# A change to a kernel

A Trainium2 kernel in raw Bass. Each change is traced through the code before it is run; then its result is given, and at the end why.

## The inputs

From the reference program:

~~~python
kernel_name = 'mk_gnn_resnorm_d4_gnn_r16_5ad15f'
~~~

The reference program's inputs, by name, type and shape:

~~~text
x: float32 [3125, 128]
src: int32 [103125]
dst: int32 [103125]
edge_weight: float32 [103125]
L0_gnn_Wq: float32 [128, 128]
L0_gnn_bq: float32 [128]
L0_gnn_Wk: float32 [128, 128]
L0_gnn_bk: float32 [128]
L0_gnn_Wv: float32 [128, 128]
L0_gnn_bv: float32 [128]
L0_gnn_Wo: float32 [128, 128]
L0_gnn_bo: float32 [128]
L0_gnn_ln1_g: float32 [128]
L0_gnn_ln1_b: float32 [128]
L0_gnn_W1: float32 [128, 512]
L0_gnn_b1: float32 [512]
L0_gnn_W2: float32 [512, 128]
L0_gnn_b2: float32 [128]
L0_gnn_ln2_g: float32 [128]
L0_gnn_ln2_b: float32 [128]
L1_gnn_W_self: float32 [2, 128, 128]
L1_gnn_b_self: float32 [2, 128]
L1_gnn_W_neigh: float32 [2, 128, 128]
L1_gnn_b_neigh: float32 [2, 128]
L1_gnn_layer_bias: float32 [2, 128]
L1_gnn_W_agg: float32 [128, 128]
L1_gnn_b_agg: float32 [128]
L2_gnn_W1l: float32 [128, 128]
L2_gnn_b1l: float32 [128]
L2_gnn_W1r: float32 [128, 128]
L2_gnn_b1r: float32 [128]
L2_gnn_a1: float32 [4, 32]
L2_gnn_c1: float32 [128]
L2_gnn_g1: float32 [128]
L2_gnn_be1: float32 [128]
L2_gnn_W2l: float32 [128, 128]
L2_gnn_b2l: float32 [128]
L2_gnn_W2r: float32 [128, 128]
L2_gnn_b2r: float32 [128]
L2_gnn_a2: float32 [4, 32]
L2_gnn_c2: float32 [128]
L2_gnn_g2: float32 [128]
L2_gnn_be2: float32 [128]
L2_gnn_W3l: float32 [128, 128]
L2_gnn_b3l: float32 [128]
L2_gnn_W3r: float32 [128, 128]
L2_gnn_b3r: float32 [128]
L2_gnn_a3: float32 [1, 128]
L2_gnn_c3: float32 [128]
L2_gnn_g3: float32 [128]
L2_gnn_be3: float32 [128]
L3_gnn_W: float32 [128, 128]
L3_gnn_b: float32 [128]
L3_gnn_gamma: float32 [128]
L3_gnn_beta: float32 [128]
~~~

## The kernel

This version passes the check below. Parts that the changes do not touch are left out, as marked.

~~~python
from contextlib import ExitStack
import concourse.bass as bass
import concourse.mybir as mybir
F32 = mybir.dt.float32
I32 = mybir.dt.int32
ALU = mybir.AluOpType
ACT = mybir.ActivationFunctionType
BF16 = mybir.dt.bfloat16
X_AXIS = mybir.AxisListType.X
P = 128
N_NODES = 3125
N_EDGES = 103125
D = 128
BLOCKS = -(-N_NODES // P)
GROUP = 4
WIDE = GROUP * D
# ... lines 17 to 33 left out
STEP_COLS = -(-STEPS // P)
# ... lines 35 to 81 left out
LOCALS = 8
# ... lines 83 to 89 left out
        self.sem, self.base = sem, 0
    def at(self, n):
        return n + self.base
    def advance(self, n):
        self.base += n
# ... lines 95 to 115 left out
        self.eng, self.count, self.n = eng, count, 0
# ... lines 117 to 182 left out
        (name, e, after, emit), g = self.ordered["tensor"][at]
# ... lines 184 to 188 left out
        for at in self.of_group[self.groups[-1]]:
# ... lines 190 to 200 left out
def grp(t, g, width=WIDE):
# ... lines 202 to 207 left out
def row_of_nodes(row):
    return row[:, :].rearrange("p (o d) -> p o d", o=1).to_broadcast([P, GROUP, D])
# ... lines 210 to 213 left out
def transpose_steps(B, name, src, dst, after):
    def turn(eng, g):
        for k in range(GROUP):
            c = g * WIDE + k * D
# ... lines 218 to 222 left out
def matmul_step(name, B, parts, after):
    def mm(eng, g):
        for k in range(GROUP):
            c = g * WIDE + k * D
# ... lines 227 to 231 left out
def add_row_step(name, dst, src, row, op, after):
    def f(eng, g):
        r = row[:, :].rearrange("p (o d) -> p o d", o=1).to_broadcast([P, GROUP, D])
        return eng.tensor_tensor(over_groups(grp(dst, g)), over_groups(grp(src, g)), r, op)
    return (name, "vector", after, f)
def add_step(name, dst, a, b, after, op=ALU.add):
    return (name, "vector", after, lambda eng, g: eng.tensor_tensor(grp(dst, g), grp(a, g), grp(b, g), op))
def scale_heads_step(name, dst, src, factor, heads, after):
    n = GROUP * heads
    def f(eng, g):
        s = grp(factor, g, n).rearrange("p (m o) -> p m o", o=1).to_broadcast([P, n, D // heads])
# ... lines 243 to 248 left out
def layernorm_steps(B, name, dst, src, after, gamma=None, beta=None):
    st, mv, rs = B.ln_stats, B.ln_mean_var, B.ln_rstd
    def stats(eng, g):
        for k in range(GROUP):
            ins = eng.bn_stats(st[:, bass.ds((g * GROUP + k) * 6, 6)], src[:, bass.ds(g * WIDE + k * D, D)])
# ... lines 254 to 260 left out
        return eng.activation(grp(rs, g, GROUP), var, ACT.Sqrt, bias=B.eps[:, 0:1])
    def inverse(eng, g):
        return eng.reciprocal(grp(rs, g, GROUP), grp(rs, g, GROUP))
    def block_of(g, k):
        return (bass.ds(g * WIDE + k * D, D), mv[:, bass.ds((g * GROUP + k) * 2, 1)],
# ... lines 266 to 316 left out
        self.B, self.tab, self.dst_f, self.step_f, self.ones = B, tab, dst_f, step_f, ones
# ... lines 318 to 325 left out
        self.before, self.after = B.sb(ctx, "before", [P, P]), B.sb(ctx, "after", [P, P])
# ... lines 327 to 352 left out
def sort_edges_if_needed(B, order):
    nc = B.nc
    tab, keys, counters, placed = order.tab, order.keys, order.counters, order.placed
    flag, before, after, edge_p, zero = order.flag, order.before, order.after, order.edge_p, order.zero
    token, wait_holder = B.count("sort_token").sem, B.count("sort_wait_holder").sem
    moved_in = [B.count(f"sort_moved{j}").sem for j in range(5)]
    with ExitStack() as ctx:
        row_i = B.sb(ctx, "row_i", [P, P], I32)
        row, same, part = (B.sb(ctx, n, [P, P]) for n in ("row", "same", "part"))
# ... lines 362 to 380 left out
        count_steps = [
            dma_step(lambda c: (row_i[:, :], chunk_of("dst", c).to_broadcast([P, P]))),
# ... lines 383 to 388 left out
            ("vector", 1, lambda e, c: e.tensor_scalar(same[:, :], row[:, :], key[:, 0:1], None, ALU.is_equal)),
            tt(part, same, before, ALU.mult), total_of(rank, part),
            tt(part, same, after, ALU.mult), total_of(later, part), total_of(total, same),
# ... lines 392 to 453 left out
class FirstQueries:
    def __init__(self, B, parts_ctx, ctx):
        w = {n: B.ins["L0_gnn_" + n] for n in ("Wq", "Wk", "Wv", "bq", "bk", "bv")}
        self.table = B.dram("kv", [NODES_PAD, 2 * D])
        self.q = q = B.sb(parts_ctx, "q", [P, GROUPS * WIDE], side="right")
        k_, v_, xt = (B.sb(ctx, n, [P, GROUPS * WIDE], side="right") for n in ("k", "v", "xt"))
# ... lines 460 to 462 left out
        before = "xt"
# ... lines 464 to 472 left out
def lay_out_edges(B, queries):
# ... lines 474 to 479 left out
    B.keys = B.dram("keys", [L + 2, 1])
    keys = B.keys.tensor
    flat = {"src": ins["src"], "dst": ins["dst"], "w": ins["edge_weight"]}
    with ExitStack() as ctx:
# ... lines 484 to 501 left out
        local = B.sb(ctx, "local", [P, STEP_COLS, P])
# ... lines 503 to 538 left out
        with nc.Block() as block:
# ... lines 540 to 572 left out
            def _(eng):
# ... lines 574 to 591 left out
                link(eng.tensor_tensor(
                    entered[:, :, :],
                    first_step[:, :].rearrange("p (o b) -> p o b", o=1).to_broadcast([P, STEP_COLS, BLOCKS - 1]),
                    step_f[:, :].rearrange("p (s o) -> p s o", o=1).to_broadcast([P, STEP_COLS, BLOCKS - 1]),
# ... lines 596 to 637 left out
        B.tab = tab
        with nc.Block() as block:
# ... lines 640 to 653 left out
            def _(eng):
                link = Chain(eng, ve)
                eng.tensor_copy(src_f[:, :, :], rows["src"][:, :, :])
                eng.tensor_copy(B.part[:, 0:1], step_f[:, 0:1])
                eng.tensor_scalar(B.part[:, 1:2], step_f[:, 0:1], -1.0, None, ALU.mult)
                eng.memset(B.part[:, 2:3], 1.0)
                base = base_f[:, :].rearrange("p (c o) -> p c o", o=1).to_broadcast([P, STEP_COLS, P])
                link(eng.tensor_tensor(local[:, :, :], rows["dst"][:, :, :], base, ALU.subtract))
                link(eng.tensor_scalar(local_b[:, :, :], local[:, :, :], -1.0, float(P), ALU.max, ALU.min))
                link(eng.tensor_scalar(local[:, :, :], local[:, :, :], -0.5, P - 0.5, ALU.max, ALU.min))
                link(eng.tensor_tensor(key[:, :, :], local[:, :, :], base, ALU.add))
# ... lines 665 to 668 left out
            def _(eng):
                eng.wait_ge(ve.sem, ve.at(3))
                for j, t in enumerate((src_f, local)):
# ... lines 672 to 686 left out
def one_hot(B, eng, dst, step):
    loc = B.edge_local[:, bass.ds(step, GROUP)].rearrange("p (k o) -> p k o", o=1).to_broadcast([P, GROUP, P])
    io = B.iota[:, :].rearrange("p (o n) -> p o n", o=1).to_broadcast([P, GROUP, P])
    return eng.tensor_tensor(dst, io, loc, ALU.is_equal)
# ... lines 691 to 695 left out
        self.B, self.eng = B, eng
# ... lines 697 to 702 left out
        return self.eng.snap(self.regs[at], min_val=0, max_val=(1 << 30) - 1)
# ... lines 704 to 717 left out
        self.lo, self.at, self.w = (B.sb(ctx, n, [P, A_PAD]) for n in ("adj_lo", "adj_at", "adj_w"))
# ... lines 719 to 723 left out
def lay_out_adjacency(B, A, free):
# ... lines 725 to 730 left out
    with ExitStack() as ctx:
# ... lines 732 to 748 left out
        at, lo, dst = (B.sb(ctx, n, [P, A_COLS, P]) for n in ("a_at", "a_lo", "a_dst"))
# ... lines 750 to 825 left out
        with nc.Block() as block:
# ... lines 827 to 836 left out
            def _(eng):
# ... lines 838 to 895 left out
                link(eng.tensor_tensor(dst[:, :, :], rows["dst"][:, :, :], window[:, :].rearrange(
                    "p (c o) -> p c o", o=1).to_broadcast([P, A_COLS, P]), ALU.subtract))
# ... lines 898 to 929 left out
def dot_scores_and_adjacency(B, A, table, heads, queries, logits, loads):
# ... lines 931 to 933 left out
    with ExitStack() as ctx:
        rows = B.sb(ctx, "rows", [P, RING_STEPS * width])
        local = B.sb(ctx, "local_ring", [P, LOCALS, WIDE], BF16)
        off = B.sb(ctx, "off", [P, 2, WIDE], BF16)
        hot_t = B.sb(ctx, "hot_t", [P, 2, WIDE])
        z = B.sb(ctx, "z", [P, 2, WIDE])
        lo = B.sb(ctx, "lo_hot", [P, A_HOTS, A_GROUP, P])
        at = B.sb(ctx, "at_hot", [P, A_HOTS, A_GROUP, SPAN])
# ... lines 942 to 944 left out
        local_in = [B.count(f"local{h}") for h in range(LOCALS // FETCHED)]
        index, off_made, hot_made, asked, zed = (B.count(n) for n in ("index", "off", "hot", "asked", "zed"))
# ... lines 947 to 954 left out
        with nc.Block() as block:
# ... lines 956 to 983 left out
            def _(eng):
# ... lines 985 to 987 left out
                def make_hot_t(n, slot, ring, landed_at):
                    eng.wait_ge(asked.sem, asked.at(1) + n)
                    eng.wait_ge(local_in[ring // FETCHED].sem, landed_at)
                    eng.activation(off[:, slot, :], local[:, ring, :], ACT.Square, bias=B.part[:, 1:2]).then_inc(off_made.sem, 1)
                    eng.wait_ge(off_made.sem, off_made.at(1) + n)
                    eng.activation(hot_t[:, slot, :], off[:, slot, :], ACT.Relu, bias=B.part[:, 2:3], scale=-1.0
                                   ).then_inc(hot_made.sem, 1)
                def fetch(n, slot):
                    eng.dma_start(local[:, slot:slot + FETCHED, :].rearrange("p k w -> p (k w)"),
                                  bass.AP(tensor=B.local_rows.tensor, offset=n * WIDE, ap=[[0, P], [1, FETCHED * WIDE]])
# ... lines 998 to 1040 left out
            def _(eng):
                eng.sem_inc(zed.sem, RING_GROUPS * 2)
                def make_adjacency_hots(n, slot):
                    eng.wait_ge(summed.sem, summed.at(A_PAIRS) + n * A_PAIRS)
                    for k in range(0, A_GROUP, 2):
                        ins = eng.tensor_tensor(at[:, slot, k:k + 2, :],
                                                A.iota[:, :].rearrange("p (o n) -> p o n", o=1).to_broadcast([P, 2, SPAN]),
                                                steps_of(A.at, n, k).to_broadcast([P, 2, SPAN]), ALU.is_equal)
                    ins.then_inc(hots.sem, 1)
                    for k in range(A_GROUP):
                        c = bass.ds(n * A_GROUP + k, 1)
                        ins = eng.tensor_scalar(lo[:, slot, k, :], B.iota[:, :], A.lo[:, c], A.w[:, c], ALU.is_equal, ALU.mult)
# ... lines 1053 to 1069 left out
            def _(eng):
# ... lines 1071 to 1077 left out
                with eng.Fori(0, RING_TURNS) as i:
                    for q in range(RING_GROUPS):
# ... lines 1080 to 1085 left out
                        eng.wait_ge(hot_made.sem, hot_made.at(1) + n)
                        eng.wait_ge(zed.sem, zed.at((RING_GROUPS - 1) * 2) + n * 2)
                        for k in range(GROUP):
                            at_block = blocks.block(fours[q % 2], k) * D
                            ins = eng.matmul(B.ps[:, (q % 2) * 512 + k * D:(q % 2) * 512 + (k + 1) * D],
                                             hot_t[:, q % 2, k * P:(k + 1) * P], queries[:, bass.ds(at_block, D)],
# ... lines 1092 to 1118 left out
        hot_made.advance(STEP_GROUPS + 1)
# ... lines 1120 to 1128 left out
def node_row_steps(B, name, dst, scratch, ones, per_node, after):
    def spread(eng, g):
        for k in range(GROUP):
            ins = eng.activation(scratch[:, g * WIDE + k * P:g * WIDE + (k + 1) * P], B.ident[:, :], ACT.Copy,
# ... lines 1133 to 1145 left out
    def __init__(self, B, ctx, side="left", groups=range(GROUPS)):
        self.B, self.groups = B, list(groups)
# ... lines 1148 to 1162 left out
def adjacency_pass(B, x, pieces, beside=None, then=None):
    nc = B.nc
    loaded, used = pieces.loaded, pieces.used
    with nc.Block() as block:
# ... lines 1167 to 1174 left out
        def _(eng):
            eng.matmul(B.bank(GROUPS - 1), B.zeros[:, 0:P], B.zeros[:, :], start=True, stop=True, skip_group_check=True)
            for n, (g, c) in enumerate(pieces.order):
                eng.wait_ge(loaded[n % RING].sem, loaded[n % RING].at(16 * (n // RING + 1)))
                for h in range(HI_PIECE):
                    b = c * HI_PIECE + h
                    ins = eng.matmul(B.ps[:, g * WIDE:g * WIDE + pieces.width(g) * P], x[:, b * D:(b + 1) * D],
# ... lines 1182 to 1201 left out
class BesideFirstPass:
# ... lines 1203 to 1208 left out
        self.B, self.turned, self.biases, self.loads = B, turned, biases, loads
# ... lines 1210 to 1219 left out
        self.both = B.sb(ctx, "both", [PORTIONS, PORTION])
# ... lines 1221 to 1228 left out
        B = self.B
# ... lines 1230 to 1243 left out
        B, ve, dma, stored = self.B, self.ve, self.dma, self.stored
# ... lines 1245 to 1267 left out
    def vector(self, eng):
        B, ve, dma, pe = self.B, self.ve, self.dma, self.pe
        kr, masks, flag, rows, both = self.kr, self.masks, self.flag, self.rows, self.both
# ... lines 1271 to 1279 left out
        eng.tensor_scalar(self.upper, B.iota[:, :], B.part[:, 0:1], None, ALU.is_ge)
# ... lines 1281 to 1283 left out
        head = kr[:, :, 1:2].to_broadcast([P, STEP_COLS, P])
        tail = kr[:, :, P:P + 1].to_broadcast([P, STEP_COLS, P])
        eng.tensor_tensor(flag[:, 0, :], kr[:, :, 0], kr[:, :, 1], ALU.is_equal)
        link(eng.tensor_tensor(flag[:, 1, :], kr[:, :, 1], kr[:, :, P], ALU.is_equal))
# ... lines 1288 to 1291 left out
        eng.tensor_tensor(masks[:, :, SAME_AT + 1:SAME_AT + P], kr[:, :, 2:P + 1], kr[:, :, 1:P], ALU.is_equal)
        link(eng.tensor_tensor(masks[:, :, FIRST01_AT:FIRST01_AT + P], here, head, ALU.is_equal))
# ... lines 1294 to 1305 left out
        link(eng.tensor_scalar(B.first_hot[:, 0, :], self.bank(2 * P, PORTIONS), B.part[:, 0:1], None, ALU.is_equal))
        link(eng.tensor_scalar(B.first_hot[:, 1, :], B.first_hot[:, 0, :], -1.0, 1.0, ALU.mult, ALU.add))
        eng.wait_ge(dma.sem, dma.at(16 * (STEP_COLS + 1)))
        go, through = self.flag_row[:, 0, :], self.flag_row[:, 1, :]
        each_head = both[:, :].rearrange("p (o s) -> p o s", o=1).to_broadcast([PORTIONS, MOST_HEADS, PORTION])
# ... lines 1311 to 1340 left out
def gat_pass(B, table, heads, att, xt, xl, own, w_r, b_r, make_end):
# ... lines 1342 to 1344 left out
    SUM_BANKS, ASK_BANK, TURN_BANK = 4, 4, 6
    HOTS, MIXES = 4, 4
# ... lines 1347 to 1349 left out
    with ExitStack() as ctx:
        rows = B.sb(ctx, "rows", [P, RING_PORTIONS, PORTION_GROUPS, GROUP * LINE])
        index = B.sb(ctx, "index", [P, RING_PORTIONS, PORTION], I32)
        local = B.sb(ctx, "local_ring", [P, LOCALS, WIDE], BF16)
        hot_t = B.sb(ctx, "hot_t", [P, HOTS, WIDE])
        z = B.sb(ctx, "z", [P, 2, WIDE])
        lg = B.sb(ctx, "logits", [P, RING_PORTIONS, P])
        hot = B.sb(ctx, "vhot", [P, MIXES, WIDE])
        mix = B.sb(ctx, "mix", [P, MIXES, WIDE])
        mask = B.sb(ctx, "mask", [P, RING_PORTIONS, MASK_WIDE])
        row_mask = B.sb(ctx, "row_mask", [1, RING_PORTIONS, ROW_WIDE])
        queries = B.sb(ctx, "xr", [P, GROUPS * WIDE])
# ... lines 1362 to 1373 left out
        local_in = [B.count(f"local{h}") for h in range(LOCALS // FETCHED)]
        masks_in = [B.count(f"masks{h}") for h in range(RING_PORTIONS)]
        asked_index, hot_made, asked, zed, reduced = (
            B.count("gat_" + n) for n in ("index", "hot", "asked", "zed", "reduced"))
        soft, turned, kept, stored = (B.count("gat_" + n) for n in ("soft", "turned", "kept", "stored"))
        hot_v, mixed, used, moved, blank = (B.count("gat_" + n) for n in ("hot_v", "mixed", "used", "moved", "blank"))
        wait_holder = B.count("wait_holder")
        picked = [B.count(f"gat_picked{half}") for half in range(2)]
        end = make_end(z[:, :, :].rearrange("p s w -> p (s w)"), hot)
        targets, of_nodes = (B.count("gat_" + n) for n in ("targets", "of_nodes"))
        NODE_OPS = 5
        def node_op(g, k):
            return g * NODE_OPS + k
        def run_portions(eng, emit):
            with eng.Fori(0, 1):
                emit(0, 0, 0, True, False)
            with eng.Fori(0, 1):
                emit(1, 1, 0, True, True)
            with eng.Fori(0, PORTIONS // RING_PORTIONS) as i:
                emit(i * RING_PORTIONS + 2, 2, i, True, True)
                emit(i * RING_PORTIONS + 3, 0, i + 1, True, True)
                emit(i * RING_PORTIONS + 4, 1, i + 1, True, True)
            emit(PORTIONS, 2, PORTIONS // RING_PORTIONS, False, True)
            emit(PORTIONS + 1, 0, PORTIONS // RING_PORTIONS + 1, False, False)
        def summed(p, q, ahead):
            if not isinstance(p, int):
                return True
            return 0 <= p * PORTION_GROUPS + q + ahead - BEHIND < STEP_GROUPS
        def turned_in(k):
            return B.bank(TURN_BANK + k % 2)
        def bank_after(four, shift, banks):
            return ((four // (1 << (shift + 2)) + banks) % SUM_BANKS).with_bounds(min_val=0, max_val=SUM_BANKS - 1) * 512
        def in_portion(t, q):
            return t.rearrange("p (h s) -> p s h", h=heads)[:, q * GROUP:(q + 1) * GROUP, :]
        def by_head(row):
            return row.rearrange("p (h s) -> p h s", h=heads)
        def mask_of(slot, at, n):
            return mask[0:R, slot, at:at + n]
        def row_of(slot, at, n):
            return row_mask[:, slot, at:at + n].rearrange("p (o s) -> p o s", o=1).to_broadcast([1, heads, n])
        def scan_row(slot, at):
            return row_mask[:, slot, at:at + heads * OPEN]
        def flat(t):
            return t[:, :, :].rearrange("p h s -> p (h s)")
        with nc.Block() as block:
            @block.gpsimd
            def _(eng):
                def portion(p, slot, turn, scored, weighed):
                    if not scored:
                        return
                    eng.wait_ge(asked_index.sem, asked_index.at(1) + p)
                    for q in range(PORTION_GROUPS):
                        eng.wait_ge(mixed.sem, mixed.at(1 + q) + p * PORTION_GROUPS)
                        eng.sem_inc(wait_holder.sem, 1)
# ... lines 1428 to 1438 left out
            def _(eng):
                eng.sem_inc(stored.sem, 16 * RING_PORTIONS)
                def fetch(n, ring):
                    if not (isinstance(n, int) and n < LOCALS):
                        eng.wait_ge(hot_made.sem, hot_made.at(FETCHED - LOCALS) + n)
                    eng.dma_start(local[:, ring:ring + FETCHED, :].rearrange("p k w -> p (k w)"),
                                  bass.AP(tensor=B.local_rows.tensor, offset=n * WIDE, ap=[[0, P], [1, FETCHED * WIDE]])
# ... lines 1446 to 1474 left out
            def _(eng):
                def ask(p, slot):
                    eng.activation(index[:, slot, :], B.edge_src[:, bass.ds(p * PORTION, PORTION)], ACT.Copy).then_inc(asked_index.sem, 1)
                def make_hot(v, m):
# ... lines 1479 to 1484 left out
                    eng.activation(hot[:, v % MIXES, :], hot[:, v % MIXES, :], ACT.Relu, bias=B.part[:, 2:3], scale=-4.0).then_inc(hot_v.sem, 1)
# ... lines 1486 to 1525 left out
                eng.wait_ge(blank.sem, blank.at(1))
                moved_blocks = [BlockRegisters(B, eng, PORTION_GROUPS) for h in range(RING_PORTIONS)]
                run_portions(eng, portion)
                last = (GROUPS - 1) % SUM_BANKS * 512
                eng.activation(B.sums[:, GROUPS * WIDE:(GROUPS + 1) * WIDE], B.ps[:, last:last + WIDE], ACT.Copy).then_inc(moved.sem, 1)
                for regs in moved_blocks:
                    regs.free()
                end.scalar(eng)
            @block.vector
            def _(eng):
                first_block = [eng.alloc_register(f"first{B.fresh()}") for h in range(RING_PORTIONS)]
                eng.memset(kept_max[:, :, :, :, :], 0.0)
                if R < P:
                    eng.memset(lg[:, :, :], 0.0)
                    eng.memset(carry_row[:, :, :], 0.0)
                    for t in (top, ex, total, run, scans):
                        eng.memset(t[:, :], 0.0)
                eng.memset(ones[:, :], 1.0)
                eng.memset(row_b[:, :, PORTION:OPEN], -BIG)
                eng.memset(row_f[:, :, 0:1], -BIG)
                eng.memset(sum_before[:, :], 0.0).then_inc(blank.sem, 1)
                eng.wait_ge(blank.sem, blank.at(1))
                eng.sem_inc(soft.sem, OPS)
                eng.sem_inc(zed.sem, 1)
# ... lines 1550 to 1556 stand in the diff
                    def link(ins):
                        soft_n[0] += 1
                        ins.then_inc(soft.sem, 1)
                        eng.wait_ge(soft.sem, soft.at(soft_n[0]) + p * OPS)
                    def turned_at(k):
                        eng.wait_ge(turned.sem, turned.at(k - TURNED) + p * TURNED)
                    def kept_at(k):
                        eng.wait_ge(kept.sem, kept.at(k - KEPT) + p * KEPT)
                    def scan_maxima():
                        kept_at(1)
                        eng.wait_ge(masks_in[other].sem, masks_in[other].at(16 * (heads + 1))
                                    + (turn if slot else turn - 1) * (16 * (heads + 1)))
                        reset = mask_of(other, RESET_AT, P + 1)
                        link(eng.tensor_tensor_scan(scans[0:R, 0:P], reset[:, 0:P], lt[0:R, :], -BIG, ALU.add, ALU.max))
                        link(eng.tensor_tensor_scan(backwards(scans[0:R, P:2 * P]), backwards(reset[:, 1:P + 1]),
                                                    backwards(scans[0:R, 0:P]), -BIG, ALU.add, ALU.max))
                    def take_ends():
                        turned_at(2)
                        bank = turned_in(1)
                        link(eng.tensor_copy(row_f[:, :, 1:OPEN], by_head(bank[0:1, 0:R])))
                        link(eng.tensor_copy(row_b[:, :, 0:PORTION], by_head(bank[0:1, P:P + R])))
                    def carry_maxima():
                        link(eng.tensor_tensor_scan(flat(open_f), scan_row(other, FWD_AT), flat(row_f), -BIG, ALU.add, ALU.max))
# ... lines 1580 to 1605 left out
                    def rescale():
# ... lines 1607 to 1616 left out
                        link(eng.tensor_tensor(sums, sums, scale[:, :].rearrange("p (h o) -> p h o", o=1).to_broadcast([P, heads, dim]),
                                               ALU.mult))
                    def add_totals():
                        link(eng.scalar_tensor_tensor(out=total[0:R, :], in0=mask_of(other, FIRST01_AT, P), scalar=carry[0:R, 2:3],
                                                      in1=run[0:R, :], op0=ALU.mult, op1=ALU.add))
                        assert soft_n[0] == OPS
                    def weigh(v, m, of):
                        eng.wait_ge(used.sem, used.at(1) + m)
                        weights = in_portion(alpha[:, :], v).rearrange("p s (h o) -> p s h o", o=1)
                        for k in range(0, GROUP, GROUP // 2):
                            half = slice(k, k + GROUP // 2)
                            ins = eng.tensor_tensor(over_groups(mix[:, v % MIXES, :])[:, half, :].rearrange("p k (h d) -> p k h d", h=heads),
                                                    lined(rows[:, of, v, :])[:, half, 0:D].rearrange("p k (h d) -> p k h d", h=heads),
                                                    weights[:, half, :, :].to_broadcast([P, GROUP // 2, heads, dim]), ALU.mult)
                        ins.then_inc(mixed.sem, 1)
                    early = {1: take_ends, 2: take_carry, 4: rescale}
                    late = (scan_maxima, carry_maxima, maxima, carry_sums, add_totals)
                    for q in range(PORTION_GROUPS):
                        n = p * PORTION_GROUPS + q
                        zz = z[:, q % 2, :]
                        if scored:
                            here = landed[slot * PORTION_GROUPS + q]
                            eng.wait_ge(asked.sem, asked.at(3) + n)
                            eng.wait_ge(here.sem, here.at(16 * GROUP) + turn * (16 * GROUP))
                            eng.tensor_tensor(over_groups(zz), over_groups(B.bank(ASK_BANK + q % 2)), lined(rows[:, slot, q, :])[:, :, 0:D], ALU.add).then_inc(zed.sem, 1)
                            eng.wait_ge(zed.sem, zed.at(2) + n)
                            a = att[:, :].rearrange("p (o d) -> p o d", o=1).to_broadcast([P, GROUP // 2, D])
                            for k in range(0, GROUP, GROUP // 2):
                                half = over_groups(zz)[:, k:k + GROUP // 2, :]
                                ins = eng.scalar_tensor_tensor(out=half, in0=half, scalar=0.0, in1=a, op0=ALU.max, op1=ALU.mult)
                            ins.then_inc(reduced.sem, 1)
                        if weighed and q in early:
                            early[q]()
                        if scored:
                            eng.wait_ge(reduced.sem, reduced.at(2 * q + 1) + p * SCORED)
                            eng.tensor_reduce(in_portion(lg[:, slot, 0:R], q), zz.rearrange("p (k h d) -> p k h d", k=GROUP, h=heads),
                                              X_AXIS, ALU.add).then_inc(reduced.sem, 1)
                        if scored and q == PORTION_GROUPS - 1:
                            eng.wait_ge(reduced.sem, reduced.at(2 * PORTION_GROUPS) + p * SCORED)
                            all_logits = lg[:, slot, 0:R].rearrange("p (h q k) -> p q k h", h=heads, k=GROUP)
                            linear = rows[:, slot, :, :].rearrange("p q (k c) -> p q k c", c=LINE)[:, :, :, D:D + heads]
                            eng.tensor_tensor(all_logits, all_logits, linear, ALU.add).then_inc(reduced.sem, 1)
                        if weighed and q < len(late):
                            late[q]()
                        if summed(p, q, 1):
                            back = 1 if q + 1 >= BEHIND - PORTION_GROUPS else 2
                            weigh((q + 1 - BEHIND) % PORTION_GROUPS, p * PORTION_GROUPS + (q + 1 - BEHIND), (slot - back) % RING_PORTIONS)
                        if weighed and q == 2:
                            scan_sums()
                        if scored:
                            at = (q + 3) % LOCALS
                            eng.wait_ge(asked.sem, asked.at(2) + n)
                            make_hot_t(n + 3, at, local_in[at // FETCHED].at(16 * ((q + 3) // LOCALS + 1)) + p * 16)
                def node_targets():
                    done = [0]
                    def link(ins):
                        done[0] += 1
                        ins.then_inc(of_nodes.sem, 1)
                        eng.wait_ge(of_nodes.sem, of_nodes.at(done[0]))
                    row = b_r[:, :].rearrange("p (o d) -> p o d", o=1).to_broadcast([P, GROUP, D])
                    a = att[:, :].rearrange("p (o d) -> p o d", o=1).to_broadcast([P, GROUP, D])
                    for g in range(GROUPS):
                        x, zz = grp(queries, g), z[:, g % 2, :]
                        eng.wait_ge(targets.sem, targets.at(g + 1))
                        link(eng.tensor_tensor(over_groups(x), over_groups(B.bank(ASK_BANK + g % 4)), row, ALU.add))
                        link(eng.tensor_tensor(over_groups(zz), over_groups(x), row_part(xl, g), ALU.add))
                        link(eng.scalar_tensor_tensor(out=over_groups(zz), in0=over_groups(zz), scalar=0.0, in1=a, op0=ALU.max, op1=ALU.mult))
                        mine = grp(own, g, GROUP * heads)
                        link(eng.tensor_reduce(mine, zz.rearrange("p (m d) -> p m d", d=dim), X_AXIS, ALU.add))
                        mine = mine.rearrange("p (k h) -> p k h", h=heads)
                        link(eng.tensor_tensor(mine, mine, linear_part(xl, g, heads), ALU.add))
                    assert done[0] == NODE_OPS * GROUPS
                node_targets()
                for n in range(3):
                    make_hot_t(n, n, local_in[0].at(16))
                run_portions(eng, portion)
                for r in first_block:
                    eng.free_register(r)
                eng.wait_ge(moved.sem, moved.at(STEP_GROUPS + 3))
                end.vector(eng)
            @block.tensor
            def _(eng):
                eng.sem_inc(asked.sem, 2)
                eng.sem_inc(used.sem, MIXES)
                eng.sem_inc(moved.sem, 2)
                for g in range(GROUPS):
                    if g >= 4:
                        eng.wait_ge(of_nodes.sem, of_nodes.at(node_op(g - 4, 1)))
                    for k in range(GROUP):
                        c = g * WIDE + k * D
                        ins = eng.matmul(B.bank(ASK_BANK + g % 4)[:, k * D:(k + 1) * D], xt[:, c:c + D], w_r[:, :], start=True, stop=True)
                    ins.then_inc(targets.sem, 1)
                for b in range(SUM_BANKS):
                    eng.matmul(B.bank(b), B.zeros[:, 0:P], B.zeros[:, :], start=True, stop=True, skip_group_check=True)
                blocks = BlockRegisters(B, eng, RING_PORTIONS * PORTION_GROUPS)
                def ask(n, slot, four):
                    at = (ASK_BANK + slot % 2) * 512
                    eng.wait_ge(hot_made.sem, hot_made.at(1) + n)
                    for k in range(GROUP):
                        at_block = blocks.block(four, k) * D
                        ins = eng.matmul(B.ps[:, at + k * D:at + (k + 1) * D], hot_t[:, slot, k * P:(k + 1) * P],
                                         queries[:, bass.ds(at_block, D)], start=True, stop=True)
                    ins.then_inc(asked.sem, 1)
                def portion(p, slot, turn, scored, weighed):
# ... lines 1721 to 1724 left out
                    def turn_logits():
                        at = (TURN_BANK + 0 % 2) * 512
                        eng.wait_ge(reduced.sem, reduced.at(0) + p * SCORED)
                        eng.transpose(B.ps[:, at:at + P], lg[:, (slot - 1) % RING_PORTIONS, :], B.ident[:, :]).then_inc(turned.sem, 1)
                    def turn_ends():
                        at = (TURN_BANK + 1 % 2) * 512
# ... lines 1731 to 1733 left out
                    def turn_carry():
                        at = (TURN_BANK + 2 % 2) * 512
# ... lines 1736 to 1738 left out
                    def turn_weights():
                        at = (TURN_BANK + 3 % 2) * 512
# ... lines 1741 to 1743 left out
                    def turn_sums():
                        at = (TURN_BANK + 4 % 2) * 512
# ... lines 1746 to 1749 left out
                    def turn_totals():
                        at = (TURN_BANK + 5 % 2) * 512
# ... lines 1752 to 1776 left out
                    for q in range(PORTION_GROUPS):
# ... lines 1778 to 1784 left out
                        if scored:
                            eng.wait_ge(zed.sem, zed.at(1) + n)
                            ask(n + 1, (q + 1) % HOTS, next_of[q])
# ... lines 1788 to 1792 left out
                eng.wait_ge(blank.sem, blank.at(1))
                with eng.Fori(0, 1):
                    ask(0, 0, blocks.load(0, 1, 0)[0])
                run_portions(eng, portion)
                blocks.free()
                end.tensor(eng)
        for t in range(RING_PORTIONS):
            turns = len(range(t, PORTIONS, RING_PORTIONS))
            masks_in[t].advance(16 * (heads + 1) * turns)
            for q in range(PORTION_GROUPS):
                landed[t * PORTION_GROUPS + q].advance(16 * GROUP * turns)
        for h, c in enumerate(local_in):
            c.advance(16 * len(range(h * FETCHED, ASKED_FOR, LOCALS)))
        asked_index.advance(PORTIONS + 2)
        hot_made.advance(ASKED_FOR)
        asked.advance(STEP_GROUPS + 3)
        zed.advance(STEP_GROUPS + 1)
        reduced.advance(SCORED * PORTIONS)
        soft.advance(OPS * (PORTIONS + 1))
        turned.advance(TURNED * PORTIONS)
        kept.advance(KEPT * PORTIONS)
        stored.advance(16 * (RING_PORTIONS + PORTIONS))
        hot_v.advance(2 * STEP_GROUPS)
        mixed.advance(STEP_GROUPS + RING_PORTIONS * PORTION_GROUPS)
        used.advance(STEP_GROUPS + MIXES)
        moved.advance(STEP_GROUPS + 3)
        blank.advance(1)
        end.done()
        targets.advance(GROUPS)
        of_nodes.advance(NODE_OPS * GROUPS)
class LastWeights:
    LINKS = 11
    def __init__(self, B, ctx, heads, own):
        self.B, self.heads, self.own = B, heads, own
        self.we, self.ws, self.top, self.tot, self.new = (
            B.sb(ctx, n, [P, BLOCKS_PAD * heads]) for n in ("we", "ws", "top", "tot", "new"))
        self.none = B.sb(ctx, "none", [P, BLOCKS_PAD])
        self.picked = [B.count(f"gat_picked{half}") for half in range(2)]
        self.small, self.exps = B.count("gat_small"), B.count("gat_exps")
    def sync(self, eng):
        pass
    def tensor(self, eng):
        pass
    def scalar(self, eng):
        eng.wait_ge(self.small.sem, self.small.at(6))
        eng.activation(self.we[:, :], self.we[:, :], ACT.Exp)
        eng.activation(self.ws[:, :], self.ws[:, :], ACT.Exp).then_inc(self.exps.sem, 1)
    def vector(self, eng):
        B, heads, own = self.B, self.heads, self.own
        we, ws, top, tot, new, none = self.we, self.ws, self.top, self.tot, self.new, self.none
        link = Chain(eng, self.small)
        def by_node(t):
            return t[:, :].rearrange("p (b h) -> p b h", h=heads)
        eng.tensor_scalar(none[:, :], B.degree[:, :], 0.5, -BIG, ALU.is_lt, ALU.mult)
        for half, (lo, hi) in enumerate(((0, HALVES[0][1] * GROUP), (HALVES[1][0] * GROUP, BLOCKS))):
            eng.wait_ge(self.picked[half].sem, self.picked[half].at(16 * (hi - lo)))
            has = B.has_edges[:, lo:hi].rearrange("p (b o) -> p b o", o=1).to_broadcast([P, hi - lo, heads])
            eng.tensor_tensor(B.extra_sums[:, lo:hi, 0:heads], B.got[:, lo:hi, 0, 0:heads], has, ALU.mult)
            link(eng.tensor_tensor(B.extra_sums[:, lo:hi, heads:2 * heads], B.got[:, lo:hi, 1, 0:heads], has, ALU.mult))
        link(eng.tensor_tensor(by_node(top), extras(B, heads, 2 * heads),
                               none[:, :].rearrange("p (b o) -> p b o", o=1).to_broadcast([P, BLOCKS_PAD, heads]), ALU.add))
# ... lines 1854 to 1868 left out
class NextTable:
    SMALL = 9
    def __init__(self, B, scratch, products, wt, following, heads, own, next_heads, xl, h, table):
        self.B, self.wt, self.following, self.heads, self.own, self.xl, self.h, self.table = B, wt, following, heads, own, xl, h, table
# ... lines 1873 to 1895 left out
        B, wt, h, heads, place = self.B, self.wt, self.h, self.heads, self.place
# ... lines 1897 to 1916 left out
        eng.activation(grp(self.h, g), self.B.bank(g), ACT.Relu, scale=self.wt["g_col"][:, 0:1], bias=self.wt["be_col"][:, 0:1]
                       ).then_inc(self.kept.sem, 1)
    def vector(self, eng):
        B, wt, following, heads, own, xl, h = self.B, self.wt, self.following, self.heads, self.own, self.xl, self.h
# ... lines 1921 to 1937 left out
        def smalls(half, lo, hi):
# ... lines 1939 to 1941 left out
            has = B.has_edges[:, lo:last].rearrange("p (b o) -> p b o", o=1).to_broadcast([P, last - lo, heads])
# ... lines 1943 to 1945 left out
            link(eng.tensor_tensor(by_block(top, lo, hi), B.extra_sums[:, lo:hi, heads:2 * heads],
                                   none[:, lo:hi].rearrange("p (b o) -> p b o", o=1).to_broadcast([P, hi - lo, heads]), ALU.add))
# ... lines 1948 to 1954 left out
            link(eng.tensor_tensor(w[:, :, at], w[:, :, at], tot[:, at].rearrange("p (o n) -> p o n", o=1).to_broadcast(
                [P, 2, (hi - lo) * heads]), ALU.mult))
            assert n[0] == SMALL * (half + 1)
        def weigh(dst, j, g):
            m = GROUP * heads
            f = grp(w[:, j, :], g, m).rearrange("p (m o) -> p m o", o=1).to_broadcast([P, m, dim])
            rows = grp(dst, g).rearrange("p (m d) -> p m d", m=m)
            return eng.tensor_tensor(rows, rows, f, ALU.mult)
        def add_row(g, src, row):
            r = row[:, :].rearrange("p (o d) -> p o d", o=1).to_broadcast([P, GROUP, D])
            return over_groups(src), r
        def sums(a, b):
            for g in range(a, b):
                did(weigh(h, 0, g), ("e", g))
            for g in range(a, b):
                lines = row_part(xl, g).rearrange("p k (h d) -> p k h d", h=heads)
                own_weight = grp(w[:, 1, :], g, GROUP * heads).rearrange("p (k h o) -> p k h o", k=GROUP, o=1)
                did(eng.tensor_tensor(lines, lines, own_weight.to_broadcast([P, GROUP, heads, dim]), ALU.mult), ("s", g))
# ... lines 1973 to 1979 left out
            for g in range(a, b):
                wait_for("c", g)
                for k in range(GROUP):
                    ins = eng.bn_stats(B.ln_stats[:, bass.ds((g * GROUP + k) * 6, 6)], h[:, bass.ds(g * WIDE + k * D, D)])
# ... lines 1984 to 2023 left out
    def tensor(self, eng):
        B, h = self.B, self.h
        def turn(g):
            eng.wait_ge(self.normed.sem, self.normed.at(g + 1))
            for k in range(GROUP):
                c = g * WIDE + k * D
                ins = eng.transpose(B.ps[:, c:c + D], h[:, c:c + D], B.ident[:, :])
            ins.then_inc(self.turned.sem, 1)
        def make(g):
            eng.wait_ge(self.kept.sem, self.kept.at(g + 1))
            for k in range(GROUP):
                c = g * WIDE + k * D
# ... lines 2036 to 2202 left out
def value_pass(B, heads, extra, extra_width):
    nc = B.nc
    dim = D // heads
    with ExitStack() as ctx:
        vals = B.sb(ctx, "vals", [P, BODY_GROUPS, WIDE])
        hot = B.sb(ctx, "vhot", [P, BODY_GROUPS, GROUP, P])
        hot_b = B.sb(ctx, "vhot_b", [P, BODY_GROUPS, GROUP, P], BF16)
        mix = B.sb(ctx, "mix", [P, BODY_GROUPS, WIDE])
# ... lines 2211 to 2213 left out
        mixed, used, hot_made, halved, split = (B.count(n) for n in ("mixed", "used", "vhot", "halved", "split"))
        blank = B.count("blank")
# ... lines 2216 to 2218 left out
        def part(q, j):
            return parts[:, q, :, j * EXTRA:j * EXTRA + extra_width]
        with nc.Block() as block:
# ... lines 2222 to 2229 left out
            def _(eng):
                eng.wait_ge(blank.sem, blank.at(1))
                with eng.Fori(0, TURNS) as i:
                    for q in range(BODY_GROUPS):
                        n = i * BODY_GROUPS + q
                        eng.wait_ge(used.sem, used.at(1) + n)
                        eng.activation(part(q, 0), extras_of(n), ACT.Copy).then_inc(halved.sem, 1)
                        eng.wait_ge(hot_made.sem, hot_made.at(1) + n)
                        eng.activation(hot_b[:, q, :, :], hot[:, q, :, :], ACT.Copy).then_inc(halved.sem, 1)
                        eng.wait_ge(split.sem, split.at(1) + n * 2)
                        eng.activation(part(q, 1), rest[:, q, :, 0:extra_width], ACT.Copy).then_inc(halved.sem, 1)
            @block.gpsimd
            def _(eng):
                with eng.Fori(0, TURNS) as i:
                    for q in range(BODY_GROUPS):
                        n = i * BODY_GROUPS + q
                        eng.wait_ge(halved.sem, halved.at(1) + n * 3)
                        eng.tensor_tensor(rest[:, q, :, 0:extra_width], extras_of(n), part(q, 0), ALU.subtract
                                          ).then_inc(split.sem, 1)
                        eng.wait_ge(halved.sem, halved.at(3) + n * 3)
                        eng.tensor_tensor(part(q, 2), rest[:, q, :, 0:extra_width], part(q, 1), ALU.subtract
                                          ).then_inc(split.sem, 1)
            @block.vector
            def _(eng):
                eng.memset(B.extra_sums[:, :, :], 1.0)
                eng.memset(parts[:, :, :, :], 0.0).then_inc(blank.sem, 1)
                eng.sem_inc(mixed.sem, BODY_GROUPS)
                with eng.Fori(0, TURNS) as i:
                    for q in range(BODY_GROUPS):
                        n = i * BODY_GROUPS + q
                        eng.wait_ge(used.sem, used.at(1) + n)
                        one_hot(B, eng, hot[:, q, :, :], n * GROUP).then_inc(hot_made.sem, 1)
                        eng.wait_ge(loaded[q].sem, loaded[q].at(16) + i * 16)
                        f = extra[:, bass.ds(n * (GROUP * EXTRA), GROUP * EXTRA)].rearrange(
                            "p (k c) -> p k c", c=EXTRA)[:, :, 0:heads].rearrange(
                            "p k (h o) -> p k h o", o=1).to_broadcast([P, GROUP, heads, dim])
# ... lines 2266 to 2292 left out
        hot_made.advance(STEP_GROUPS)
        halved.advance(3 * STEP_GROUPS)
        split.advance(2 * STEP_GROUPS)
        blank.advance(1)
# ... lines 2297 to 2300 left out
    sums = B.extra_sums[:, 0:BLOCKS, :]
# ... lines 2302 to 2320 left out
def attention_layer(B, queries, parts_ctx, allocate):
# ... lines 2322 to 2324 left out
    with ExitStack() as ctx:
# ... lines 2326 to 2358 left out
        def hidden_mm(c):
            return lambda eng, g: eng.matmul(B.bank(g), w1[:, c * D:(c + 1) * D],
                                             tr[:, g * WIDE:(g + 1) * WIDE], start=True, stop=True)
# ... lines 2362 to 2371 left out
        before = "ht"
# ... lines 2373 to 2396 left out
        orders = {"tensor": [(OUT, 0), (OUT, 1), (TURNED, 0), (INNER, 0), (TURNED, 1), (INNER, 1), (SECOND, 0), (SECOND, 1)],
                  "scalar": [(OUT, 0), (OUT, 1), (FIRST, 0), (TURNED, 0), (FIRST, 1), (INNER, 0), (TURNED, 1), (INNER, 1),
                             (SECOND, 0), (SECOND, 1)]}
        node_sweeps(B, out, first, turned, inner, second, orders=orders, beside=fetch)
# ... lines 2401 to 2445 left out
class GatTiles:
    def __init__(self, B, ctx):
        self.xl = B.sb(ctx, "xl", [P, BLOCKS_PAD * LINE])
        self.sums = B.sb(ctx, "moved_sums", [P, max((GROUPS + 1) * WIDE, STEP_COLS * MASK_WIDE)])
        B.sums = self.sums[:, 0:(GROUPS + 1) * WIDE]
        self.h = self.sums[:, WIDE:(GROUPS + 1) * WIDE]
# ... lines 2452 to 2465 left out
def gatv2_layers(B, gat, table, last):
    xl, h, weights = gat.xl, gat.h, gat.weights
    for layer, heads in ((1, 4), (2, 4), (3, 1)):
        wt = weights[layer]
        with ExitStack() as lctx:
# ... lines 2471 to 2491 left out
            steps += [scale_heads_step("e", h, h, we, heads, []),
                      ("s", "vector", [], lambda eng, g: eng.tensor_tensor(
                          row_part(xl, g), row_part(xl, g),
                          grp(ws, g, GROUP).rearrange("p (k o) -> p k o", o=1).to_broadcast([P, GROUP, D]), ALU.mult)),
# ... lines 2496 to 2506 left out
class LastLayer:
    def __init__(self, B, ctx):
        self.B, self.ctx = B, ctx
    def allocate(self):
        B, ctx = self.B, self.ctx
        self.a, self.tr, self.root_row = (B.sb(ctx, n, [P, GROUPS * WIDE], side="right") for n in ("na", "ntr", "root_row"))
# ... lines 2513 to 2540 left out
    adjacency_pass(B, last.a, last.pieces, then=GroupSteps(B, steps + gelu + end, last.pieces))
def build(nc, ins, out):
    with ExitStack() as ctx:
        B = Builder(nc, ctx, ins, out)
        B.ps = ctx.enter_context(nc.psum_tensor("sums", [P, 8 * 512], F32))
        B.x = B.sb(ctx, "x", [P, GROUPS * WIDE])
        B.ident = B.sb(ctx, "ident", [P, P])
        B.zeros = B.sb(ctx, "zeros", [P, 512], mybir.dt.bfloat16)
        B.iota = B.sb(ctx, "iota", [P, P])
        B.eps = B.sb(ctx, "eps", [P, 1])
        B.part = B.sb(ctx, "part", [P, 3])
        B.edge_src, B.edge_local = (B.sb(ctx, n, [P, STEPS_PAD]) for n in ("edge_src", "edge_local"))
        B.first_hot = B.sb(ctx, "first_hot", [P, 2, PORTIONS])
        B.node_at = B.sb(ctx, "node_at", [P, BLOCKS], I32)
        B.has_edges = B.sb(ctx, "has_edges", [P, BLOCKS])
        B.got = B.sb(ctx, "got", [P, BLOCKS, 2, 4])
        B.index_ring = B.sb(ctx, "index_ring", [P, RING_STEPS], I32)
        B.blocks = B.sb(ctx, "blocks", [1, STEPS_PAD], mybir.dt.uint8)
        B.ln_stats = B.sb(ctx, "ln_stats", [P, BLOCKS_PAD * 6])
        B.ln_mean_var = B.sb(ctx, "ln_mean_var", [P, BLOCKS_PAD * 2])
        B.ln_rstd = B.sb(ctx, "ln_rstd", [P, BLOCKS_PAD])
        B.degree, B.degree_1, B.inv_degree, B.root_degree = (
            B.sb(ctx, n, [P, BLOCKS_PAD]) for n in ("degree", "degree_1", "inv_degree", "root_degree"))
        B.extra_sums = B.sb(ctx, "extra_sums", [P, BLOCKS_PAD, EXTRA])
        B.spool = B.dram("spool", [STEP_GROUPS * P, WIDE])
        B.local_rows = B.dram("local_rows", [STEPS_PAD * P], BF16)
        B.adj = B.dram("adj", [BLOCKS * P, A_WIDE])
        B.masks = B.dram("masks", [STEPS, MASK_WIDE])
        B.row_masks = B.dram("row_masks", [PORTIONS, ROW_WIDE])
        B.maxima = B.dram("maxima", [P * STEPS, 8])
# ... lines 2571 to 2575 left out
        with ExitStack() as gat_ctx:
            with ExitStack() as node_ctx:
                tiles, gcn = [], []
                def allocate():
                    tiles.extend(B.sb(node_ctx, f"node{j}", [P, GROUPS * WIDE], side="right") for j in range(6))
# ... lines 2581 to 2602 left out
~~~

## The check

Each version is built for the chip and then run in the instruction-level simulator with its race detector on. The run must end, and the outputs must be finite and agree with the reference within bounds. A version can fail by a data race, a semaphore race, a deadlock, NaN or inf, wrong values, a read of memory that it has not written, or a refusal by the build. The simulator fills memory that was never written with NaN and refuses most reads of bytes that still belong to an earlier tile.

## Change 1, to the kernel above

~~~diff
--- before.py
+++ after.py
@@ -1550,7 +1550,7 @@
                 eng.sem_inc(mixed.sem, RING_PORTIONS * PORTION_GROUPS)
                 def make_hot_t(n, at, landed_at):
                     eng.wait_ge(local_in[at // FETCHED].sem, landed_at)
-                    eng.tensor_scalar(hot_t[:, at % HOTS, :], local[:, at, :], B.part[:, 0:1], None, ALU.is_equal).then_inc(hot_made.sem, 1)
+                    eng.tensor_scalar(hot_t[:, at % HOTS, :], local[:, at, :], B.part[:, 0:1], B.part[:, 2:3], ALU.is_equal, ALU.mult).then_inc(hot_made.sem, 1)
                 def portion(p, slot, turn, scored, weighed):
                     other = (slot - 1) % RING_PORTIONS
                     soft_n = [0]
~~~

### Trace

1. The diff has one hunk, inside `make_hot_t` of the vector block of `gat_pass`. The `tensor_scalar` that fills `hot_t[:, at % HOTS, :]` from `local[:, at, :]` keeps its first scalar `B.part[:, 0:1]` with `ALU.is_equal`, and gains a second scalar `B.part[:, 2:3]` with `ALU.mult`. The increment of `hot_made` by 1 stays. No wait, slot or shape changes.

2. What does the new operand hold? `B.part = B.sb(ctx, "part", [P, 3])` has three fp32 columns, so `2:3` is the last one and lies in bounds. In `lay_out_edges` the vector engine writes `eng.tensor_copy(B.part[:, 0:1], step_f[:, 0:1])`, then -1.0 times the same into `1:2`, then `eng.memset(B.part[:, 2:3], 1.0)`. The memset covers all 128 partitions with 1.0. Multiplying the 0/1 result of `is_equal` by 1.0 gives the same 0 or 1 exactly.

3. Does anything later overwrite column 2? The printed lines use `B.part` as a source only: `bias=B.part[:, 1:2]` and `bias=B.part[:, 2:3]` in `dot_scores_and_adjacency`, `B.part[:, 0:1]` in `BesideFirstPass.vector`, and `bias=B.part[:, 2:3]` in the scalar block of `gat_pass` with `scale=-4.0`. That last Relu forms a one-hot only if column 2 is 1.0, so it needs the same value in the same pass. The tile lives in the outermost context of `build`, so its bytes are not handed to another tile.

4. Is the new read ordered after the memset? The memset is on the vector queue and carries no increment of its own. After it comes `link(eng.tensor_tensor(local...))`, which increments and waits, then further links. The ScalarE page of the Trainium skill describes strict FIFO queues for VectorE, while the VectorE page warns that same-engine reads can be stale with no semaphore. Here the linked instruction after the memset completes before the engine passes the wait, and several blocks and passes separate it from `gat_pass`. Column 0 is written by an unlinked copy two instructions earlier in the same run and is read by this very instruction, so the column-2 write is covered by the same chain of later waits and block ends.

5. The attribution in step 4 needs correction: the FIFO statement stands in the TensorE and PSUM pages of the Trainium skill, not the ScalarE one. The ordering argument is unaffected.

6. Is the instruction legal? Two pointer scalars must share a dtype, by the Trainium skill's page on DVE scalar operands; both are slices of one F32 tile. Both have 128 partitions starting at 0, like `local` and `hot_t`, so start quadrants agree. The form with two pointer scalars already stands in `make_adjacency_hots`: `eng.tensor_scalar(lo[...], B.iota[:, :], A.lo[:, c], A.w[:, c], ALU.is_equal, ALU.mult)`. The same argument order and the same two operations are used. The stream here is BF16 with an fp32 output, as before; the engine computes in fp32.

7. Could the order of operations be wrong? op0 is `is_equal` with `part[:,0]`, op1 is `mult` with `part[:,2]`. For partition 5 and local value 5: 5 == 5 gives 1, times 1.0 is 1. For local value 128 (clipped padding) or -1: equality gives 0, times 1.0 is 0. Neither NaN nor a sign change arises, since 1.0 is finite.

8. Slots and counts. The prologue calls `make_hot_t(n, n, local_in[0].at(16))` for n = 0, 1, 2, writing hot slots 0, 1, 2 and bringing `hot_made` to 3. In portion 0, q = 0, `at` is 3, so hot slot 3 is written after `asked.at(2) + 0`; q = 1 gives at = 4, hot slot 0, after `asked.at(2) + 1`, which is 3. The tensor engine seeds `asked` with 2 and adds 1 per ask, so 3 means ask 0 has finished with slot 0. A middle group n reuses slot (n + 3) % 4 = (n - 1) % 4 after `asked` 2 + n, meaning ask n - 1 is done. The last group follows the same formula, and `hot_made.advance(ASKED_FOR)` still matches one increment per call. The `fetch` wait on `hot_made` still releases a `local` slot only after its read.

9. Concurrent reads of `B.part` by the scalar engine and the vector engine are read with read and cannot race. No new tile is allocated, so space is unchanged. The instruction may run slower, but every consumer waits on `hot_made`.

10. Weighing: the riskiest new access is the read of `B.part[:, 2:3]`. The line `eng.memset(B.part[:, 2:3], 1.0)` followed by linked instructions closes both its value and its order. The expectation is unchanged results and a clean run.

Verdict before the run: it passes the check (chance of passing: 96 in 100).

### Result

The version passed the check. It also gave the right result on a Trainium2 chip.

## Why change 1 passed

A near version failed with a data race:

~~~text
PsumBankConflict: PSUM bank conflict (core 0): PE WRITE(sums) and the earlier DVE READ(sums) both use PSUM bank 6, partitions 0-31, and nothing orders them: the earlier instruction is DVE instruction #3656 and engine PE is only synchronized with DVE instructions through #3655.
Prior Instruction I-11982 : DVE TensorTensor wait:S[s_local0]>=464 out=[dt.float32@hot_t_281_set+1024:[[2048, 128], [1, 512]]] in=[dt.bfloat16@local_ring_280_set+1024:[[4096, 128], [1, 512]], dt.float32@sums_set+3456:[[4096, 128], [0, 512]]] op=AluOpType.is_equal  update:S[s_gat_hot]++1
[cut]
~~~

From that version to this one:

~~~diff
--- before.py
+++ after.py
@@ -1400,6 +1400,4 @@
                 return True
             return 0 <= p * PORTION_GROUPS + q + ahead - BEHIND < STEP_GROUPS
-        att_in_bank = B.ps[:, TURN_BANK * 512 + 2 * P:TURN_BANK * 512 + 3 * P]
-        lane_in_bank = B.ps[:, TURN_BANK * 512 + 3 * P:TURN_BANK * 512 + 3 * P + 1]
         def turned_in(k):
             return B.bank(TURN_BANK + k % 2)
@@ -1553,5 +1551,5 @@
                 def make_hot_t(n, at, landed_at):
                     eng.wait_ge(local_in[at // FETCHED].sem, landed_at)
-                    eng.tensor_tensor(hot_t[:, at % HOTS, :], local[:, at, :], lane_in_bank.to_broadcast([P, WIDE]), ALU.is_equal).then_inc(hot_made.sem, 1)
+                    eng.tensor_scalar(hot_t[:, at % HOTS, :], local[:, at, :], B.part[:, 0:1], B.part[:, 2:3], ALU.is_equal, ALU.mult).then_inc(hot_made.sem, 1)
                 def portion(p, slot, turn, scored, weighed):
                     other = (slot - 1) % RING_PORTIONS
@@ -1643,5 +1641,5 @@
                             eng.tensor_tensor(over_groups(zz), over_groups(B.bank(ASK_BANK + q % 2)), lined(rows[:, slot, q, :])[:, :, 0:D], ALU.add).then_inc(zed.sem, 1)
                             eng.wait_ge(zed.sem, zed.at(2) + n)
-                            a = att_in_bank.rearrange("p (o d) -> p o d", o=1).to_broadcast([P, GROUP // 2, D])
+                            a = att[:, :].rearrange("p (o d) -> p o d", o=1).to_broadcast([P, GROUP // 2, D])
                             for k in range(0, GROUP, GROUP // 2):
                                 half = over_groups(zz)[:, k:k + GROUP // 2, :]
@@ -1690,7 +1688,4 @@
                     assert done[0] == NODE_OPS * GROUPS
                 node_targets()
-                eng.tensor_copy(lane_in_bank, B.part[:, 0:1])
-                eng.tensor_copy(att_in_bank, att[:, :]).then_inc(blank.sem, 1)
-                eng.wait_ge(blank.sem, blank.at(2))
                 for n in range(3):
                     make_hot_t(n, n, local_in[0].at(16))
@@ -1822,5 +1817,5 @@
         used.advance(STEP_GROUPS + MIXES)
         moved.advance(STEP_GROUPS + 3)
-        blank.advance(2)
+        blank.advance(1)
         end.done()
         targets.advance(GROUPS)
~~~

The place that could most easily break is the operand that `make_hot_t` compares against. Its read carries only `then_inc(hot_made.sem, 1)`. The tensor engine's `turn_logits` writes bank 6 (`TURN_BANK + 0 % 2`) after waiting on `reduced`, not on that read.

In the near version the operand was `lane_in_bank`. The message's offset 3456 is 6*512 + 3*128, so it lies in that bank. The DVE read #3656 writes hot slot 2 from local slot 2, offset 1024 in both, and PE is synchronized only through #3655. The cut message does not name the PE instruction. Likely it is the transpose in `turn_logits`, released by the `all_logits` add just before a `make_hot_t` at the end of a portion.

Here the scalars are `B.part[:, 0:1]` and `B.part[:, 2:3]`, allocated by `B.sb`. The instruction therefore touches no PSUM, and the missing order does no harm. `eng.memset(B.part[:, 2:3], 1.0)`, followed by linked instructions in an earlier block, makes the multiplication exact.

The deciding rule is that two engines on one PSUM bank and quadrant need an order, even at different addresses. It comes from the message and from the Trainium skill's page on PSUM.

The trace in hindsight. Steps 2 and 4 decided it: the column holds 1.0 and was written and waited past long before. Step 4 is false in "The ScalarE page of the Trainium skill describes strict FIFO queues for VectorE"; the TensorE and PSUM pages say that, as step 5 corrects. Step 9's "read with read and cannot race" holds because `B.part` is SBUF; in PSUM such reads of one bank and quadrant collide, and the trace never drew that line. Step 8's slot formula (n + 3) % 4 needs `PORTION_GROUPS` to be a multiple of 4, and its last-count claim needs `ASKED_FOR`; neither value is printed. The simulator pass supports both there. The chip run separately gave the right result.

To carry over. When a change adds or moves a scalar operand of a vector instruction, check which memory holds it: an SBUF constant needs its writer ordered before it, while a PSUM one also needs every other engine's access to that bank and quadrant ordered against the read.
